# A change to a kernel

A Trainium2 kernel in raw Bass. Each change is traced through the code before it is run; then its result is given, and at the end why.

## The inputs

The reference program's inputs, by name, type and shape:

~~~text
L0_attn_x: float32 [1, 8192, 512]
L0_attn_W_q: float32 [512, 512]
L0_attn_W_k: float32 [512, 512]
L0_attn_W_v: float32 [512, 512]
L0_attn_W_o: float32 [512, 512]
L0_attn_beta_param: float32 [16]
L0_ffn_attention_mask: float32 [4, 1, 2048, 2048]
L0_ffn_position_ids: int32 [4, 2048]
L0_ffn_router_w: float32 [512, 1]
L0_ffn_router_b: float32 [1]
L0_ffn_wq: float32 [512, 512]
L0_ffn_wk: float32 [512, 512]
L0_ffn_wv: float32 [512, 512]
L0_ffn_wo: float32 [512, 512]
L0_ffn_w1: float32 [512, 2048]
L0_ffn_w2: float32 [2048, 512]
L0_ffn_ln1: float32 [512]
L0_ffn_ln2: float32 [512]
~~~

## The kernel

This version passes the check below. Parts that the changes do not touch are left out, as marked.

~~~python
from contextlib import ExitStack
import numpy as np
import concourse.bass as bass
from concourse import mybir
F32 = mybir.dt.float32
F32R = mybir.dt.float32r
BF16 = mybir.dt.bfloat16
I32 = mybir.dt.int32
U32 = mybir.dt.uint32
ALU = mybir.AluOpType
ACT = mybir.ActivationFunctionType
AX = mybir.AxisListType
def alone(eng, sem):
    eng.sem_inc(sem, 1)
P = 128
# ... lines 16 to 21 left out
def infini_attention(nc, x, wqT, wkT, wvT, woT, beta, router_w, router_b, wq_d, wk_d, out, ident, inv, thr, idx,
                     held):
    T, D = x.shape
    H = beta.shape[1]
    DK = D // H
    SEG = 64
    G = D // P
    J = P // DK
    TILES = 2
    SEGS = 4
    BT = TILES * P
    NB = T // BT
    VW = DK + 1
    SCALE = float(DK) ** -0.5
    AHEAD = NB // 2 + 1
    CHOICE = NB // 2
# ... lines 38 to 48 left out
    with ExitStack() as ctx:
        def sb(name, shape, dt=F32):
            return ctx.enter_context(nc.sbuf_tensor(name, shape, dt))
        def sem(name):
            return ctx.enter_context(nc.semaphore(name))
# ... lines 54 to 56 left out
        wv, wo = [(sb(f"{n}_high", [P, G, D], F32R), sb(f"{n}_low", [P, G, D], F32R)) for n in ("wv", "wo")]
# ... lines 58 to 80 left out
        xnT = (sb("xnT_high", [P, G, BT], F32R), sb("xnT_low", [P, G, BT], F32R))
        QT = sb("QT", [P, 2, G, BT])
        KT = sb("KT", [P, 2, G, BT])
        SQT = sb("SQT", [P, 2, G, BT])
        SKT = sb("SKT", [P, G, BT])
        ET = sb("ET", [P, 2, 2, BT])
        RT = sb("RT", [P, 2, 2, BT])
        SK = sb("SK", [P, 2, TILES, D])
# ... lines 89 to 99 left out
        Pq = sb("Pq", [P, G, J, SEG])
        PT = sb("PT", [P, G, 2 * P])
        rl = sb("rl", [P, J, G])
        w1 = sb("w1", [P, J, G])
        T1 = sb("T1", [P, D])
        T2 = sb("T2", [P, D])
        As = sb("As", [P, D])
        AT = (sb("AT_high", [P, G, P], F32R), sb("AT_low", [P, G, P], F32R))
# ... lines 108 to 111 left out
        before = sb("before", [P, P])
# ... lines 113 to 132 left out
        kk = sb("kk", [P, 1])
        digit = sb("digit", [P, 1])
        lim = sb("lim", [P, 1])
# ... lines 136 to 141 stand in the diff
        at_slot = junk[:, :].rearrange("p (j q) -> p j q", q=Q)
        number = rw[:, :].bitcast(BF16).rearrange("p (j a q) -> p j a q", a=2, q=Q)
        units = T2[:, :].bitcast(U32)
        proj = [ctx.enter_context(nc.psum_tensor(f"proj{i}", [P, 512], F32)) for i in range(2)]
        S = ctx.enter_context(nc.psum_tensor("S", [P, J, 512], F32))
        AB = ctx.enter_context(nc.psum_tensor("AB", [P, 2, 2, G, 2, DK], F32))
# ... lines 148 to 156 left out
        s_ah = sem("s_ah")
# ... lines 158 to 182 left out
        s_S = sem("s_S")
        s_sub = sem("s_sub")
        s_exp = sem("s_exp")
        s_ptp = sem("s_ptp")
        s_pt = sem("s_pt")
        s_pv = sem("s_pv")
# ... lines 189 to 192 left out
        s_am = sem("s_am")
        s_t2 = sem("s_t2")
        s_t1 = sem("s_t1")
        s_as = sem("s_as")
        s_od = sem("s_od")
        s_of = sem("s_of")
        ORDER = (["AST1", "OUT1", "KT0", "KT1", "V1", "SK1", "DEN", "OUT0"],
# ... lines 200 to 202 left out
        def order(m, b):
            skip = ()
            if m == 0:
                skip = ("AST1", "OUT1")
# ... lines 207 to 213 stand in the diff
            return n + 1 if n < NUMBERS else n
        def use(name, m):
# ... lines 216 to 222 stand in the diff
            return b, m * len(ORDER[b]) + (before + ORDER[b].index(name))
        def take(eng, name, m):
            b, k = use(name, m)
# ... lines 226 to 238 left out
        PAIRS = NB // 2 - 1
# ... lines 240 to 243 left out
        def _(sp):
# ... lines 245 to 251 left out
            def shift_v(m, p):
                moved(sp, "V1", m)
                for src, dst in halves:
                    sp.dma_start(VS[dst:dst + SEG, p, :, :, :], DV[src:src + SEG, p, :, 1, :, :]).then_inc(s_vs[p], 16)
# ... lines 256 to 262 left out
            def half(m, p, first=False, ln=True, stage1=True):
                if ln:
                    sp.wait_ge(s_xu, m + 1)
                    sp.dma_start(xin[:, p, :, :], x_t[m + 2]).then_inc(s_x[p], 16)
                if not first:
                    store(m - 1, m * 2 - 2, 0, "OUT0")
                    store(m, m * 2 - 1, 1, "OUT1")
                if m == NB - 2:
                    sp.wait_ge(s_xu, NB)
                    next_weight(KEY, wk_d)
                    got(sp, "XT1", NB - 3)
                    next_weight(QUERY, wq_d)
                if stage1:
                    shift_v(m, 1 - p)
                if AHEAD + m + 1 < NB:
                    sp.wait_ge(s_e, m + 1)
                    sp.dma_start(xe[:, :, :], x_t[AHEAD + m + 1]).then_inc(s_xe, 16)
# ... lines 280 to 290 left out
            sp.wait_ge(s_od, 32 * NB)
        @block.gpsimd
        def _(pool):
            pool.sem_inc(s_as, 1)
# ... lines 295 to 318 left out
            for q in (0, SEG):
# ... lines 320 to 322 left out
                pool.affine_select(out=causal[q:q + SEG, :], in_=causal[q:q + SEG, :], compare_op=ALU.is_ge,
                                   fill=NEG, base=0, pattern=[[-1, SEG]], channel_multiplier=1).then_inc(s_c0, 1)
                step += 1
                pool.wait_ge(s_c0, step)
            for j in range(J):
                pool.memset(headmask[DK * j:DK * j + DK, j:j + 1], 1.0).then_inc(s_c0, 1)
# ... lines 329 to 332 left out
            pool.dma_start(rw[:, :], router_w.rearrange("d a -> a d").broadcast_to([P, D])).then_inc(s_rows, 16)
# ... lines 334 to 346 left out
            pool.affine_select(out=before[:, :], in_=before[:, :], compare_op=ALU.is_gt, fill=0.0,
                               base=0, pattern=[[1, P]], channel_multiplier=-1).then_inc(s_k, 1)
            pool.wait_ge(s_k, 1)
# ... lines 350 to 356 stand in the diff
                    rows(m * 2 + a, m, a)
            half(0)
            half(1)
            for i in range(1, PAIRS):
                half(i * 2)
                half(i * 2 + 1)
            half(NB - 2)
            half(NB - 1)
        @block.scalar
        def _(act):
            def copy(dst, src):
                return act.activation(dst, src, ACT.Copy)
# ... lines 369 to 373 left out
            def next_high(n):
                act.wait_ge(s_cw[n], 16)
                copy((key_high, query_high)[n], next_raw[n]).then_inc(s_ch, 1)
            def xT(m, name, k):
                bank, _ = got(act, f"{name}{k}", m)
                copy(xnT[0][:, 2 * k:2 * k + 2, :], bank[:, :].rearrange("p (c t) -> p c t", c=2)).then_inc(s_xh, 1)
            def feature(m, k, name, raw, pn, scale, s_used):
                bank, free = got(act, f"{name}{k}", m)
# ... lines 382 to 385 left out
                act.activation(ET[:, k, :, :], v, ACT.Exp)
                act.activation(RT[:, k, :, :], v, ACT.Relu).then_inc(free, 1)
            def v_tile(m, pn, a):
                bank, free = got(act, f"V{a}", m)
                copy(DV[:, pn, a, 1, :, 0:DK], bank[:, :].rearrange("p (h d) -> p h d", h=H)).then_inc(free, 1)
            def sk_tile(m, pn, a):
                bank, free = got(act, f"SK{a}", m)
                copy(SK[:, pn, a, :], bank[:, :]).then_inc(free, 1)
# ... lines 394 to 413 stand in the diff
                if stage1:
# ... lines 415 to 423 stand in the diff
                neg_a(m, 1)
                a_t(m, 0)
                prob(m, 1)
                if stage1:
                    feature(m, 1, "KT", KT, pn, 1.0, (s_sq, m * 2 + 4))
                p_turned(m, 1)
                if stage1:
                    v_tile(m, pn, 0)
                    v_tile(m, pn, 1)
                if stage1:
                    sk_tile(m, pn, 0)
                    sk_tile(m, pn, 1)
                if ln:
                    xT(m, "XT", 0)
                if stage1:
                    den_rows(m)
                if ln:
                    xT(m, "XT", 1)
# ... lines 442 to 448 left out
            act.activation(be[:, :], bt[:, :], ACT.Exp, scale=-1.0).then_inc(s_be, 1)
            feature(None, 1, "QT", QT, 0, SCALE, None)
            high_w(3)
            for k in range(2):
                feature(None, k, "KT", KT, 0, 1.0, (s_sq, k + 1))
# ... lines 454 to 461 left out
            half(0, 0, first=True)
            half(1, 1)
            for i in range(1, PAIRS):
# ... lines 465 to 472 stand in the diff
            def link(ins):
                done[0] += 1
                ins.then_inc(s_dve, 1)
# ... lines 476 to 527 left out
            def offer(n):
                if n == SIGN:
                    link(dve.tensor_scalar(wcol[:, :], wcol[:, :], rb[:, 0:1], None, ALU.add))
                    count(wcol[:, :], 0.0, ALU.is_ge, gt[:, :])
                elif n < LEVEL:
                    b, c = STEPS[n - DIGITS]
                    link(dve.tensor_scalar(step[:, 0:c], lane[:, 1:1 + c], float(2 ** b), None, ALU.mult))
                    link(dve.tensor_tensor(cand[:, 0:c], step[:, 0:c], cur[:, 0:1].broadcast_to([P, c]),
                                           ALU.bitwise_or))
                    h = hit[:, 0:c * NT].rearrange("p (c n) -> p c n", n=NT)
                    link(dve.tensor_tensor(h, bm(y[:, :], c), bc(cand[:, 0:c].bitcast(F32), NT), ALU.is_ge))
                elif n == NUMBERS:
                    link(dve.tensor_tensor(at_slot, bc(slot[:, :], Q), bm(lane[:, 0:Q], NT), ALU.is_equal))
                elif n >= LIST:
                    j = slice((n - LIST) * PART, (n - LIST + 1) * PART)
                    dve.tensor_tensor(at_line, bc(line[:, j], P), bm(lane[:, :], PART), ALU.is_equal).then_inc(s_cnt, 1)
# ... lines 544 to 563 left out
            def accept(m):
                n = m - CHOICE
                if n == NUMBERS:
                    return
                dve.wait_ge(s_tot, offers(n))
                dve.wait_ge(s_na, m * 2 + 2)
                if n == SIGN:
                    link(dve.tensor_scalar(flag[:, :], CN[:, 0:1], float(K), None, ALU.is_ge))
                    link(dve.tensor_scalar(sign[:, :], flag[:, :], 2.0, -1.0, ALU.mult, ALU.add))
                    link(dve.tensor_scalar(kk[:, :], flag[:, :], float(K) - KNEG, KNEG, ALU.mult, ALU.add))
                    link(dve.tensor_scalar(y[:, :], wcol[:, :], sign[:, 0:1], None, ALU.mult))
                elif n < LEVEL:
                    b, c = STEPS[n - DIGITS]
                    link(dve.scalar_tensor_tensor(out=pick[:, 0:c], in0=CN[:, 0:c], scalar=kk[:, 0:1],
                                                  in1=oneT[:, 0:c], op0=ALU.is_ge, op1=ALU.mult,
                                                  accum_out=digit[:, 0:1]))
                    link(dve.tensor_scalar(keep[:, :], digit[:, :], float(2 ** b), None, ALU.mult))
                    link(dve.tensor_tensor(cur[:, :], cur[:, :], keep[:, :], ALU.bitwise_or))
                    if n == LEVEL - 1:
                        link(dve.tensor_tensor(thr[:, :], cur[:, :].bitcast(F32), sign[:, :], ALU.mult))
                elif n == LEVEL:
                    link(dve.tensor_scalar(lim[:, :], CN[:, 0:1], -1.0, float(K - 1), ALU.mult, ALU.add))
                    before_each()
                    link(dve.scalar_tensor_tensor(out=y[:, :], in0=spot[:, :], scalar=lim[:, 0:1], in1=eq[:, :],
                                                  op0=ALU.is_lt, op1=ALU.mult))
                    link(dve.tensor_tensor(chosen[:, :], gt[:, :], y[:, :], ALU.add))
                    dve.sem_inc(s_cnt, 1)
                elif n == CHOSEN:
                    before_each()
                    link(dve.tensor_scalar(away[:, :], chosen[:, :], -BIG, BIG, ALU.mult, ALU.add))
                    link(dve.tensor_tensor(spot[:, :], spot[:, :], chosen[:, :], ALU.mult))
                    link(dve.tensor_tensor(spot[:, :], spot[:, :], away[:, :], ALU.add))
                    link(dve.tensor_scalar(line[:, :], spot[:, :], 1.0 / Q, -0.5 + 0.5 / Q, ALU.mult, ALU.add))
                    link(dve.tensor_scalar(line[:, :], line[:, :], ROUND, -ROUND, ALU.add, ALU.add))
                    link(dve.scalar_tensor_tensor(out=slot[:, :], in0=line[:, :], scalar=-float(Q), in1=spot[:, :],
                                                  op0=ALU.mult, op1=ALU.add))
                elif n == LIST:
                    link(dve.tensor_copy(listed[:, :], CN[:, 0:2 * Q]))
                else:
                    link(dve.tensor_tensor(listed[:, :], CN[:, 0:2 * Q], listed[:, :], ALU.add))
                if m == NB - 1:
                    link(dve.tensor_tensor(entry[:, :], listed[:, 0:Q], listed[:, Q:2 * Q], ALU.add))
                    link(dve.scalar_tensor_tensor(out=entry[:, Q - 1:Q], in0=bottom[:, :], scalar=entry[:, 0:1],
                                                  in1=entry[:, Q - 1:Q], op0=ALU.mult, op1=ALU.add))
                    link(dve.tensor_copy(idx[:, :], entry[:, :]))
# ... lines 609 to 623 left out
            def next_low():
                dve.wait_ge(s_ch, 1)
                dve.tensor_tensor(key_low, next_raw[KEY], key_high.bitcast(F32), ALU.subtract).then_inc(s_cl, 1)
            def low_x(m, n2, name, k):
                bank, free = got(dve, f"{name}{k}", m)
# ... lines 629 to 639 stand in the diff
                                         op0=ALU.min, op1=ALU.add).then_inc(s_done, 1)
            def z_chain(n, n2, pn):
                dve.wait_ge(s_sk, n2 + 2)
                link(dve.tensor_reduce(ksum[:, :, :], SKT[:, :, :].rearrange("p g (s t) -> p g s t", s=SEGS),
# ... lines 644 to 647 left out
                for g in range(G):
                    ins = dve.tensor_tensor(Zbd[:, pn, g, 0:SEGS * J].rearrange("p (s j) -> p s j", j=J),
                                            bc(Z[:, pn, 0:SEGS, g], J), bm(headmask[:, :], SEGS), ALU.mult)
                ins.then_inc(s_zbd, 1)
                link(dve.tensor_copy(M[:, pn * SEGS:pn * SEGS + SEGS, :, DK], Z[:, pn, 0:SEGS, :]))
            def denominators(m, n2, pn):
# ... lines 654 to 657 left out
                for a in range(TILES):
                    for b in range(2):
                        r = slice(b * SEG, b * SEG + SEG)
                        o = (2 * a + b) * J
                        ins = dve.tensor_scalar(dst[r, a, :, :], rows[r, a, :, o:o + J], 1e-6, None, ALU.add)
# ... lines 663 to 665 left out
            def previous_values(m, pn):
                for a in range(TILES):
                    moved(dve, f"SK{a}", m)
                    dve.scalar_tensor_tensor(
                        out=DV[:, pn, a, 0, :, 0:DK], in0=SK[:, pn, a, :].rearrange("p (h d) -> p h d", h=H),
                        scalar=-1.0,
                        in1=rden[:, pn, a * H:a * H + H].rearrange("p (h o) -> p h o", o=1).broadcast_to([P, H, DK]),
# ... lines 673 to 683 stand in the diff
                b = sg % 2
                o = (m % 2) * SEGS + sg
                o_next = o + 1 if sg < SEGS - 1 else (1 - m % 2) * SEGS
# ... lines 687 to 709 stand in the diff
                bank, free = got(dve, f"OUT{a}", h)
                dve.tensor_tensor(xu[:, p, a, :], bank[:, :], xu[:, p, a, :], ALU.add).then_inc(free, 1)
            def router(p, col):
                for a in range(TILES):
# ... lines 714 to 722 stand in the diff
                less_max(m, 0)
                if not first:
                    out_rows(m - 1, m * 2 - 2, pn, 0)
                previous_values(None if m == 0 else m - 1, p)
                if not first:
                    low_a(m, m * 2 - 1, 1)
                if stage1:
                    sigma(m, "QT", 0, SQT[:, pn, 0:2, :], s_sq)
                if look:
                    ahead_moments(m)
                if choice:
                    offer(m - CHOICE)
                if not first:
                    out_rows(m, m * 2 - 1, pn, 1)
                m_next(m, 0)
                softmax_part(m, 0)
                if first:
# ... lines 740 to 742 left out
                if choice:
                    offer_sum(m - CHOICE)
                if not first and stage1:
                    moved(dve, "OUT1", m)
                memory_part(m, p, 0)
                m_next(m, 1)
                if ln:
                    statistics(i + 1, p)
# ... lines 751 to 758 stand in the diff
                if stage1:
                    sigma(m, "KT", 0, SKT[:, 0:2, :], s_sk)
                if ln:
                    deviation(2 * TILES if look else TILES)
                if choice:
                    accept(m)
                if stage1:
                    sigma(m, "KT", 1, SKT[:, 2:4, :], s_sk)
                    z_chain(m + 1, n2, pn)
                m_next(m, 2)
                softmax_part(m, 1)
                if ln:
# ... lines 771 to 794 left out
            def low_w(n):
# ... lines 796 to 798 left out
                dve.tensor_tensor(low[:, :, :].rearrange("p c n -> p (c n)"),
                                  raw[:, :, :, :].rearrange("p a b n -> p (a b n)"),
                                  high[:, :, :].rearrange("p c n -> p (c n)").bitcast(F32),
                                  ALU.subtract).then_inc(s_wl, 1)
# ... lines 803 to 818 left out
            sigma(None, "QT", 1, SQT[:, 0, 2:4, :], s_sq)
            normalise(1, 1)
            sigma(None, "KT", 0, SKT[:, 0:2, :], s_sk)
            sigma(None, "KT", 1, SKT[:, 2:4, :], s_sk)
# ... lines 823 to 829 left out
            half(0, 0, 0, first=True)
            half(1, 0, 1)
            for i in range(1, PAIRS):
# ... lines 833 to 842 stand in the diff
                if k == 0:
                    pe.wait_ge(s_ln, n + 1)
                bank, full = take(pe, f"{name}{k}", m)
                for c in range(2):
                    for a in range(TILES):
                        o = c * BT + a * P
                        ch = 2 * k + c
                        ins = pe.transpose(bank[:, o:o + P], xn[:, pn, a, ch * P:ch * P + P], ident[:, :])
                ins.then_inc(full, 1)
            PARTS = ((0, 0), (0, 1), (1, 0))
# ... lines 853 to 873 left out
            def values(m, a, parts=range(3)):
                bank, full = take(pe, f"V{a}", m)
                for n in parts:
                    hx, hw = PARTS[n]
# ... lines 878 to 882 left out
            def sk_rows(m, n2, a):
                if a == 0:
                    pe.wait_ge(s_sk, n2 + 2)
                bank, full = take(pe, f"SK{a}", m)
                for g in range(G):
                    ins = pe.transpose(bank[:, g * P:g * P + P], SKT[:, g, a * P:a * P + P], ident[:, :])
# ... lines 889 to 895 left out
            def den_transposes(m):
                moved(pe, "DEN", m)
                if m is not None:
                    pe.wait_ge(s_m, m * SEGS + 4)
# ... lines 900 to 907 stand in the diff
                              causal[r, :].rearrange("p (o k) -> p o k", o=1).broadcast_to([SEG, G, SEG]),
                              start=True, stop=False, skip_group_check=True)
            def scores(p, a, b):
                t = a * P + b * SEG
                for g in range(G):
                    for j in range(J):
                        q = slice(DK * j, DK * j + DK)
                        o = a * 256 + g * SEG
                        ins = pe.matmul(S[b * SEG:b * SEG + SEG, j, o:o + SEG], QT[q, p, g, t:t + SEG],
                                        KT[q, p, g, t:t + SEG], start=False, stop=(g == G - 1),
                                        skip_group_check=True)
                if b == 1:
                    ins.then_inc(s_S, 1)
# ... lines 921 to 936 left out
            def a_and_b(m, p, a):
                if a == 0:
                    pe.wait_ge(s_dsk, m * 2 + 2)
                pe.wait_ge(s_m, m * SEGS + 2 * a + 1)
                if a == 1 and m >= CHOICE and m - CHOICE != NUMBERS:
                    sums(m)
                alone(pe, s_alone_pe)
                for g in range(G):
                    for j in range(J):
                        h = g * J + j
                        for b in range(2):
                            t = slice(b * SEG, b * SEG + SEG)
                            ins = pe.matmul(AB[DK * j:DK * j + DK, b, 0, g, :, :], SK[t, p, a, h * DK:h * DK + DK],
                                            DV[t, p, a, :, h, 0:DK], start=g == 0, stop=g == G - 1,
                                            skip_group_check=True)
                ins.then_inc(s_ab, 1)
            def t_times_m(m, sg):
                b = sg % 2
                pe.wait_ge(s_na, m * 2 + sg // 2 + 1)
                pe.wait_ge(s_m, m * SEGS + sg + 1)
                alone(pe, s_alone_pe)
                for g in range(G):
                    for j in range(J):
                        q = slice(DK * j, DK * j + DK)
# ... lines 961 to 973 stand in the diff
                            q = slice(DK * j, DK * j + DK)
# ... lines 975 to 990 stand in the diff
                for g in range(G):
                    for j in range(J):
                        h = g * J + j
                        e = j % 2
                        k = slice(e * SEG, e * SEG + SEG)
                        for b in range(2):
# ... lines 997 to 1022 stand in the diff
                    as_transposes(m, m * 2 - 1, 1)
                a_and_b(m, p, 0)
                p_transposes(m, 0)
                if not first:
                    out_proj(m, 1)
                t_times_m(m, 0)
                pv(m, mh, p, 0)
                if stage1:
                    feature(m, "QT", wq, 1)
                memory(m, p, 0)
                t_times_m(m, 1)
                if stage1:
                    feature(m, "KT", wk, 0)
# ... lines 1036 to 1046 left out
                pv(m, mh, p, 1)
                if stage1:
                    values(m, 1)
                if stage1:
                    sk_rows(m, n2, 0)
                memory(m, p, 1)
                if stage1:
                    sk_rows(m, n2, 1)
                if ln:
                    x_transposes(m, m + 2, p, "XT", 0)
                t_times_m(m, 3)
                if stage1:
                    denominators(m, n, pn)
# ... lines 1060 to 1065 stand in the diff
                out_proj(m, 0)
            pe.wait_ge(s_const, 1)
            x_transposes(None, 0, 0, "XF", 0)
            x_transposes(None, 0, 0, "XF", 1)
            feature(None, "QT", wq, 0, split=0)
            feature(None, "QT", wq, 1)
            feature(None, "KT", wk, 0, split=1)
            feature(None, "KT", wk, 1)
# ... lines 1074 to 1081 left out
            mask(0, 0)
            scores(0, 0, 0)
            x_transposes(None, 1, 1, "XT", 1)
            scores(0, 0, 1)
            half(0, 0, 0, first=True)
            half(1, 0, 1)
            for i in range(1, PAIRS):
# ... lines 1089 to 1097 stand in the diff
    for _ in range(steps):
        link(dve.scalar_tensor_tensor(out=t, in0=y, scalar=-0.5, in1=y, op0=ALU.mult, op1=ALU.mult))
        link(dve.tensor_tensor(t, t, v, ALU.mult))
        link(dve.scalar_tensor_tensor(out=y, in0=t, scalar=1.5, in1=y, op0=ALU.add, op1=ALU.mult))
def rotation_steps(DK):
    return np.float32(1.0) / np.float32(10000.0) ** (np.arange(0, DK, 2, dtype=np.float32) / np.float32(DK))
def feed_forward(nc, x, maskT, positions, router_w, router_b, wq_d, wv_d, wo_d, w1_d, w2_d, ln1, ln2, ident, inv, thr, idx,
                 held,
                 out, cols_dram):
    D = x.shape[1]
    F = w1_d.shape[1]
    C = maskT.shape[0]
    H, DK = 16, 32
    Q = idx.shape[1]
    K = Q * P
    G = D // P
    J = P // DK
# ... lines 1115 to 1124 left out
    with ExitStack() as ctx:
        def sb(name, shape, dt=F32, c=ctx):
            return c.enter_context(nc.sbuf_tensor(name, shape, dt))
        def sem(name, c=ctx):
            return c.enter_context(nc.semaphore(name))
# ... lines 1130 to 1134 left out
        l1 = sb("ln", [P, D])
# ... lines 1136 to 1145 left out
        V = sb("V2", [P, Q, D], c=mid)
# ... lines 1147 to 1150 left out
        with ExitStack() as c1:
# ... lines 1152 to 1181 left out
            bank = [c1.enter_context(nc.psum_tensor(f"fb{i}", [P, 512], F32)) for i in range(6)]
# ... lines 1183 to 1224 left out
            def _(sp):
                sp.dma_start(l1[:, :], ln1.broadcast_to([P, D])).then_inc(s_l1, 16)
                for n, d in enumerate((wq_d, wv_d)):
                    sp.dma_start(raw[n], d.rearrange("(c p) n -> p c n", p=P)).then_inc(s_wd[n], 16)
                sp.dma_start(rw[:, :], router_w.rearrange("d a -> a d").broadcast_to([P, D])).then_inc(s_rw, 16)
# ... lines 1230 to 1342 left out
            def _(dve):
# ... lines 1344 to 1396 left out
                def scaled(t):
# ... lines 1398 to 1401 left out
                    dve.scalar_tensor_tensor(out=hn[:, :], in0=xs[:, t, :], scalar=mv[:, t, 0:1], in1=l1[:, :],
                                             op0=ALU.subtract, op1=ALU.mult).then_inc(s_hn, 1)
                def query_low():
                    dve.wait_ge(s_wd[0], 16)
                    dve.tensor_tensor(qlow[:, :, :], raw[0], high[QUERY].bitcast(F32), ALU.subtract).then_inc(s_low, 1)
                def value_low():
                    dve.wait_ge(s_high, 1)
                    dve.tensor_tensor(vlow[:, :, :], raw[1], vhigh[:, :, :].bitcast(F32), ALU.subtract).then_inc(s_low, 1)
                def low_h(t):
                    dve.wait_ge(s_hh, t + 1)
                    dve.tensor_tensor(hnT[1][:, :, :], bank[0][:, :].rearrange("p (g k) -> p g k", g=G),
                                      hnT[0][:, :, :].bitcast(F32), ALU.subtract).then_inc(s_hl, 1)
# ... lines 1414 to 1438 left out
                for t in range(Q):
# ... lines 1440 to 1442 left out
                    if t == LAST:
                        dve.wait_ge(s_q0h, 1)
                        dve.tensor_tensor(qst[:, :, 2:4, :], stacked(qrow[:, 0, :]), qst[:, :, 0:2, :].bitcast(F32),
                                          ALU.subtract).then_inc(s_q0l, 1)
                    dve.wait_ge(s_kh, t + 1)
                    dve.wait_ge(s_r, 2 * t + 1)
                    dve.tensor_tensor(kst[:, :, 1:4:2, :], stacked(krow[:, :]), kst[:, :, 0:4:2, :].bitcast(F32),
                                      ALU.subtract).then_inc(s_kl, 1)
# ... lines 1451 to 1472 left out
            def _(pe):
                PARTS = ((0, 0), (1, 0), (0, 1))
# ... lines 1475 to 1549 left out
        with ExitStack() as c2_:
            wo = sb("wo2", [P, G, D], c=c2_)
# ... lines 1552 to 1555 left out
            SLOTS = 5
            PTs = sb("PTs", [P, SLOTS, Q, P], c=c2_)
# ... lines 1558 to 1581 left out
            s_pv = sem("s_pv2", c2_)
# ... lines 1583 to 1597 left out
            def read_before(eng, t, h):
                n = t * H + h - SLOTS
                if n >= 0:
                    eng.wait_ge(s_pv, n // 4 + 1)
# ... lines 1602 to 1607 left out
            def _(sp):
                sp.dma_start(wo[:, :, :], wo_d.rearrange("(c p) n -> p c n", p=P)).then_inc(s_w, 16)
                sp.dma_start(l2[:, :], ln2.broadcast_to([P, D])).then_inc(s_l2, 16)
# ... lines 1611 to 1627 left out
            def _(act):
# ... lines 1629 to 1633 left out
                def take_o(t, g):
                    act.wait_ge(s_pv, t * G + (g + 1))
# ... lines 1636 to 1690 left out
            def _(dve):
# ... lines 1692 to 1701 left out
                def stack(t):
                    dve.wait_ge(s_qh, t + 1)
                    alone(dve, s_alone)
                    dve.tensor_tensor(qst[:, :, 2:4, :], q_rows(t), qst[:, :, 0:2, :].bitcast(F32),
                                      ALU.subtract).then_inc(s_ql, 1)
# ... lines 1707 to 1779 left out
            def _(pe):
# ... lines 1781 to 1799 left out
                def values(t, g, part):
# ... lines 1801 to 1810 left out
                    if part == 1:
                        ins.then_inc(s_pv, 1)
# ... lines 1813 to 1892 left out
class Up:
    EARLY = 6
    SLOTS = 4
# ... lines 1896 to 1898 left out
    PARTS = ((0, 0), (0, 1), (1, 0))
    def __init__(self, nc, ctx, big, small, fin, x1T, hidden_banks, w1_d, w2_d):
        F = w1_d.shape[1]
        self.G = fin.shape[2] // P
        self.D = fin.shape[2]
        self.NT = 2 * P
        self.PAIRS = F // P // 2
        half = big.shape[1] // 2
# ... lines 1907 to 1909 left out
        half = small.shape[1] // 2
# ... lines 1911 to 1917 left out
        def sem(name):
            return ctx.enter_context(nc.semaphore(name))
# ... lines 1920 to 1946 left out
        before = [k for k in range(n) if self.SLOT[k] == self.SLOT[n]]
# ... lines 1948 to 1953 left out
    def low(self, dve, n):
        dve.wait_ge(self.s_wh, n + 1)
        h, l = self.parts(n)
        dve.tensor_tensor(l, self.place(n), h.bitcast(F32), ALU.subtract).then_inc(self.s_wl, 1)
    def high_x(self, act, u):
        if u > 0:
            act.wait_ge(self.s_h, u * self.PAIRS)
        act.activation(self.xT[0], self.x1T[:, :, u * self.NT:u * self.NT + self.NT], ACT.Copy).then_inc(self.s_xh, 1)
    def low_x(self, dve, u):
        dve.wait_ge(self.s_xh, u + 1)
        dve.tensor_tensor(self.xT[1], self.x1T[:, :, u * self.NT:u * self.NT + self.NT], self.xT[0].bitcast(F32),
                          ALU.subtract).then_inc(self.s_xl, 1)
# ... lines 1966 to 1981 left out
def mlp(nc, up, rest, fin, wsel, idx, held, out):
    Q = rest.shape[1]
    D = rest.shape[2]
# ... lines 1985 to 1987 left out
    PAIRS = up.PAIRS
    FC = 2 * PAIRS
    PARTS = up.PARTS
    FIRST = 3
    with ExitStack() as ctx:
        def sb(name, shape, dt=F32):
            return ctx.enter_context(nc.sbuf_tensor(name, shape, dt))
        def sem(name):
            return ctx.enter_context(nc.semaphore(name))
# ... lines 1997 to 2050 left out
        def _(dve):
# ... lines 2052 to 2055 left out
            def final(u):
                dve.wait_ge(s_y, (u + 1) * PAIRS)
# ... lines 2058 to 2061 left out
            for n in range(U * PAIRS):
# ... lines 2063 to 2073 left out
                dve.tensor_tensor(gT[1][:, n % 4, :, :], g, gT[0][:, n % 4, :, :].bitcast(F32),
                                  ALU.subtract).then_inc(s_gl, 1)
# ... lines 2076 to 2084 left out
        def _(pool):
            pool.wait_ge(up.s_wl, 2 * PAIRS)
# ... lines 2087 to 2098 left out
def build(nc, x, wqT, wkT, wvT, woT, beta, maskT, positions, router_w, router_b, wq, wk, wv, wo, w1, w2, ln1, ln2,
          out):
    T = x.shape[0]
    K = T // 8
    cols_dram = nc.dram_tensor("mask_columns", [maskT.shape[0], K], F32, kind="Internal").ap()
    with ExitStack() as ctx:
        ident = ctx.enter_context(nc.sbuf_tensor("ident", [P, P], F32))
# ... lines 2106 to 2117 left out
KEY, QUERY, VALUE = 0, 1, 2
# ... lines 2119 to 2143 left out
    args.append(nc.dram_tensor("out_rows", rows, F32, kind="ExternalOutput").ap())
# ... lines 2145 to 2147 left out
~~~

## The check

Each version is built for the chip and then run in the instruction-level simulator with its race detector on. The run must end, and the outputs must be finite and agree with the reference within bounds. A version can fail by a data race, a semaphore race, a deadlock, NaN or inf, wrong values, a read of memory that it has not written, or a refusal by the build. The simulator fills memory that was never written with NaN and refuses most reads of bytes that still belong to an earlier tile.

## Change 1, to the kernel above

~~~diff
--- before.py
+++ after.py
@@ -136,6 +136,14 @@
         cur = sb("cur", [P, 1], I32)
         keep = sb("keep", [P, 1], I32)
         next_raw = [t[:, :, :, :].rearrange("p a b n -> p (a b) n") for t in (xin, xn)]
+        Pqs = (Pq[:, :, :, :], ET[:, :, :, :].rearrange("p a b t -> p (a b t)")
+               .rearrange("p (g j k) -> p g j k", g=G, j=J))
+        PTs = (PT[:, :, :], RT[:, :, :, :].rearrange("p a b t -> p (a b) t"))
+        spare = QT[:, 0, :, :].rearrange("p g t -> p (g t)")
+        T1s = (T1[:, :], spare[:, 0:D])
+        T2s = (T2[:, :], spare[:, D:2 * D])
+        Ass = (As[:, :], KT[:, 0, :, :].rearrange("p g t -> p (g t)")[:, 0:D])
+        ATs = (tuple(t[:, :, :] for t in AT), tuple(t[:, :, 0:P] for t in xnT))
         away, line, slot = eq, tot, run
         hit = xe[:, :, :].rearrange("p a n -> p (a n)")
         at_line = hit.bitcast(BF16).rearrange("p (j l) -> p j l", j=PART)
@@ -207,7 +215,7 @@
             if m == NB - 2:
                 skip = ("XT0", "XT1")
             if m >= NB - 1:
-                return [u for u in ORDER[b] if u in (("AST1", "OUT1") if m == NB else STAGE2)]
+                return [["OUT1"], ["AST1"]][b] if m == NB else [u for u in ORDER[b] if u in STAGE2]
             return [u for u in ORDER[b] if u not in skip]
         STAGE2 = ("AST0", "OUT0", "AST1", "OUT1")
         def offers(n):
@@ -216,7 +224,7 @@
             if m is None:
                 b = 0 if name in FIRST[0] else 1
                 return b, FIRST[b].index(name)
-            b = 0 if name in ORDER[0] else 1
+            b = 0 if name in ORDER[0] and (name, m) != ("AST1", NB) else 1
             if isinstance(m, int):
                 return b, len(FIRST[b]) + sum(len(order(k, b)) for k in range(m)) + order(m, b).index(name)
             before = len(FIRST[b]) + len(order(0, b)) - len(ORDER[b])
@@ -350,7 +358,8 @@
             def rows(n2, m, a):
                 pool.wait_ge(s_t2, n2 + 2)
                 pool.wait_ge(s_t1, n2 + 2)
-                pool.tensor_tensor(As[:, :], T1[:, :], T2[:, :], ALU.add).then_inc(s_as, 1)
+                k = a if m == NB - 1 else 0
+                pool.tensor_tensor(Ass[k], T1s[k], T2s[k], ALU.add).then_inc(s_as, 1)
                 pool.wait_ge(s_as, n2 + 2)
             def half(m):
                 for a in range(TILES):
@@ -394,20 +403,33 @@
             def den_rows(m):
                 bank, free = got(act, "DEN", m)
                 copy(DT[:, :], bank[:, 0:BT]).then_inc(free, 1)
-            def prob(m, a):
+            def prob(m, a, k=0):
                 act.wait_ge(s_sub, m * 2 + (a + 1))
-                act.activation(Pq[:, :, :, :], Pq[:, :, :, :], ACT.Exp).then_inc(s_exp, 1)
-            def p_turned(m, a):
-                act.wait_ge(s_ptp, m * 2 + (a + 1))
-                copy(PT[:, :, :], S[:, :, a * 256:a * 256 + 256]).then_inc(s_pt, 1)
+                act.activation(Pqs[k], Pqs[k], ACT.Exp).then_inc(s_exp, 1)
+            def p_turned(m, a, k=0, both=False):
+                act.wait_ge(s_ptp, m * 2 + (2 if both else a + 1))
+                copy(PTs[k], S[:, :, a * 256:a * 256 + 256]).then_inc(s_pt, 1)
             def neg_a(m, a):
                 act.wait_ge(s_ab, m * 2 + (a + 1))
                 copy(NA[:, :, :, :], AB[:, :, 0, :, 0, :]).then_inc(s_na, 1)
-            def a_t(h, a):
+            def a_t(h, a, k=0):
                 bank, _ = got(act, f"AST{a}", h)
-                copy(AT[0][:, :, :], bank[:, :].rearrange("p (g t) -> p g t", g=G)).then_inc(s_ah, 1)
-            def half(m, p, first=False, ln=True, stage1=True):
+                copy(ATs[k][0], bank[:, :].rearrange("p (g t) -> p g t", g=G)).then_inc(s_ah, 1)
+            def last(m):
+                neg_a(m, 0)
+                prob(m, 0)
+                a_t(m, 1)
+                prob(m, 1, 1)
+                p_turned(m, 0, 0, True)
+                p_turned(m, 1, 1, True)
+                neg_a(m, 1)
+                for n in (KEY, QUERY):
+                    next_high(n)
+                a_t(m, 0)
+                a_t(NB, 1, 1)
+            def half(m, p, first=False, ln=True):
                 pn = 1 - p
+                stage1 = True
                 prob(m, 0)
                 if not first:
                     a_t(m, 1)
@@ -415,9 +437,6 @@
                     feature(m, 0, "QT", QT, pn, SCALE, (s_sk, m * 2 + 1))
                 neg_a(m, 0)
                 p_turned(m, 0)
-                if not stage1:
-                    for n in (KEY, QUERY):
-                        next_high(n)
                 if stage1:
                     feature(m, 1, "QT", QT, pn, SCALE, (s_sk, m * 2 + 2))
                     feature(m, 0, "KT", KT, pn, 1.0, (s_sq, m * 2 + 3))
@@ -465,8 +484,7 @@
                 half(i * 2, 0)
                 half(i * 2 + 1, 1)
             half(NB - 2, 0, ln=False)
-            half(NB - 1, 1, ln=False, stage1=False)
-            a_t(NB, 1)
+            last(NB - 1)
         @block.vector
         def _(dve):
             done = [0]
@@ -629,11 +647,11 @@
                 dve.wait_ge(s_xh, n2 + (k + 1))
                 dve.tensor_tensor(xnT[1][:, 2 * k:2 * k + 2, :], bank[:, :].rearrange("p (c t) -> p c t", c=2),
                                   xnT[0][:, 2 * k:2 * k + 2, :].bitcast(F32), ALU.subtract).then_inc(free, 1)
-            def low_a(h, n, a):
+            def low_a(h, n, a, k=0):
                 bank, free = got(dve, f"AST{a}", h)
                 dve.wait_ge(s_ah, n + 1)
-                dve.tensor_tensor(AT[1][:, :, :], bank[:, :].rearrange("p (g t) -> p g t", g=G),
-                                  AT[0][:, :, :].bitcast(F32), ALU.subtract).then_inc(free, 1)
+                dve.tensor_tensor(ATs[k][1], bank[:, :].rearrange("p (g t) -> p g t", g=G),
+                                  ATs[k][0].bitcast(F32), ALU.subtract).then_inc(free, 1)
             def sigma(m, name, k, dst, s_done):
                 moved(dve, f"{name}{k}", m)
                 dve.scalar_tensor_tensor(out=dst, in0=ET[:, k, :, :], scalar=1.0, in1=RT[:, k, :, :],
@@ -673,11 +691,13 @@
                         op0=ALU.mult, op1=ALU.mult).then_inc(s_dsk, 1)
             def s_half(a):
                 return S[:, :, a * 256:a * 256 + 256].rearrange("p j (g k) -> p j g k", g=G)
-            def row_max(m, a):
-                dve.wait_ge(s_S, m * 2 + (a + 1))
+            def row_max(m, a, both=False):
+                dve.wait_ge(s_S, m * 2 + (2 if both else a + 1))
+                if both and a == 1:
+                    dve.wait_ge(s_sub, m * 2 + 1)
                 link(dve.tensor_reduce(mx[:, :, :], s_half(a), AX.X, ALU.max))
-            def less_max(m, a):
-                dve.tensor_tensor(Pq[:, :, :, :].rearrange("p g j k -> p j g k"), s_half(a),
+            def less_max(m, a, k=0):
+                dve.tensor_tensor(Pqs[k].rearrange("p g j k -> p j g k"), s_half(a),
                                   mx[:, :, :].rearrange("p j (g o) -> p j g o", o=1).broadcast_to([P, J, G, SEG]),
                                   ALU.subtract).then_inc(s_sub, 1)
             def m_next(m, sg):
@@ -687,23 +707,29 @@
                 dve.wait_ge(s_tm, m * SEGS + (sg + 1))
                 dve.tensor_tensor(M[:, o_next, :, 0:DK], AB[:, b, 0, :, 1, :], M[:, o, :, 0:DK],
                                   ALU.add).then_inc(s_m, 1)
-            def softmax_part(m, a):
-                dve.wait_ge(s_pv, m * 2 + (a + 1))
-                dve.wait_ge(s_as, m * 2 + a + 1)
+            def softmax_part(m, a, k=0, both=False):
+                dve.wait_ge(s_pv, m * 2 + (2 if both else a + 1))
+                if k == 0:
+                    dve.wait_ge(s_as, m * 2 + a + 1)
+                else:
+                    dve.wait_ge(s_t1, m * 2 + a + 1)
                 O = S[:, :, a * 256:a * 256 + G * VW].rearrange("p j (g d) -> p j g d", g=G)
                 link(dve.reciprocal(rl[:, :, :].rearrange("p j (g o) -> p j g o", o=1), O[:, :, :, DK:VW]))
                 link(dve.tensor_tensor(w1[:, :, :], rl[:, :, :], omb[:, :, :], ALU.mult))
-                dve.tensor_tensor(T1[:, :].rearrange("p (g j d) -> p j g d", g=G, j=J), O[:, :, :, 0:DK],
+                dve.tensor_tensor(T1s[k].rearrange("p (g j d) -> p j g d", g=G, j=J), O[:, :, :, 0:DK],
                                   w1[:, :, :].rearrange("p j (g o) -> p j g o", o=1).broadcast_to([P, J, G, DK]),
                                   ALU.mult).then_inc(s_t1, 1)
-            def memory_part(m, p, a):
-                dve.wait_ge(s_am, m * 2 + (a + 1))
-                R = S[:, :, (1 - a) * 256:(1 - a) * 256 + G * VW].rearrange("p j (g d) -> p j g d", g=G)
+            def memory_part(m, p, a, k=0, both=False):
+                dve.wait_ge(s_am, m * 2 + (2 if both else a + 1))
+                if k > 0:
+                    dve.wait_ge(s_t2, m * 2 + a + 1)
+                o = (a if both else 1 - a) * 256
+                R = S[:, :, o:o + G * VW].rearrange("p j (g d) -> p j g d", g=G)
                 link(dve.tensor_scalar(dq[:, :, :].rearrange("p j (g o) -> p j g o", o=1), R[:, :, :, DK:VW], 1e-6, None,
                                        ALU.add))
                 link(dve.reciprocal(dq[:, :, :], dq[:, :, :]))
                 link(dve.tensor_tensor(w2[:, :, :], dq[:, :, :], betas[:, :].rearrange("p (g j) -> p j g", j=J), ALU.mult))
-                dve.tensor_tensor(T2[:, :].rearrange("p (g j d) -> p j g d", g=G, j=J), R[:, :, :, 0:DK],
+                dve.tensor_tensor(T2s[k].rearrange("p (g j d) -> p j g d", g=G, j=J), R[:, :, :, 0:DK],
                                   w2[:, :, :].rearrange("p j (g o) -> p j g o", o=1).broadcast_to([P, J, G, DK]),
                                   ALU.mult).then_inc(s_t2, 1)
             def out_rows(h, n, p, a):
@@ -714,9 +740,34 @@
                     link(dve.tensor_tensor_reduce(junk[:, :], xn[:, p, a, :], rw[:, :], 1.0, 0.0, ALU.mult, ALU.add,
                                                   wt[:, a:a + 1]))
                 link(dve.tensor_copy(col, wt[:, :]))
-            def half(m, i, p, first=False, ln=True, stage1=True):
+            def last(m, p):
                 pn = 1 - p
-                n2 = (m + 1) * 2 if stage1 else None
+                previous_values(m - 1, p)
+                row_max(m, 0, True)
+                less_max(m, 0)
+                out_rows(m - 1, m * 2 - 2, pn, 0)
+                row_max(m, 1, True)
+                less_max(m, 1, 1)
+                low_a(m, m * 2 - 1, 1)
+                m_next(m, 0)
+                offer(m - CHOICE)
+                m_next(m, 1)
+                out_rows(m, m * 2 - 1, pn, 1)
+                m_next(m, 2)
+                softmax_part(m, 0, 0, True)
+                softmax_part(m, 1, 1, True)
+                memory_part(m, p, 0, 0, True)
+                memory_part(m, p, 1, 1, True)
+                accept(m)
+                next_low()
+                low_a(m, m * 2, 0)
+                low_a(NB, m * 2 + 1, 1, 1)
+                out_rows(m, m * 2, p, 0)
+                out_rows(NB, m * 2 + 1, p, 1)
+            def half(m, i, p, first=False, ln=True):
+                pn = 1 - p
+                stage1 = True
+                n2 = (m + 1) * 2
                 look = AHEAD + m < NB
                 choice = m >= CHOICE
                 row_max(m, 0)
@@ -751,8 +802,6 @@
                 if stage1:
                     residual(pn, m)
                     sigma(m, "QT", 1, SQT[:, pn, 2:4, :], s_sq)
-                if not stage1:
-                    next_low()
                 row_max(m, 1)
                 less_max(m, 1)
                 low_a(m, m * 2, 0)
@@ -833,10 +882,7 @@
                 half(i * 2, i, 0)
                 half(i * 2 + 1, i, 1)
             half(NB - 2, PAIRS, 0, ln=False)
-            half(NB - 1, PAIRS, 1, ln=False, stage1=False)
-            out_rows(NB - 1, 2 * NB - 2, 1, 0)
-            low_a(NB, 2 * NB - 1, 1)
-            out_rows(NB, 2 * NB - 1, 1, 1)
+            last(NB - 1, 1)
         @block.tensor
         def _(pe):
             def x_transposes(m, n, pn, name, k):
@@ -900,8 +946,9 @@
                 for c in range(TILES):
                     ins = pe.transpose(DN[:, c * P:c * P + P], DT[:, c * P:c * P + P], ident[:, :])
                 ins.then_inc(s_dnt, 1)
-            def mask(m, a):
-                pe.wait_ge(s_t2, m * 2 + a + 1)
+            def mask(m, a, waited=False):
+                if not waited:
+                    pe.wait_ge(s_t2, m * 2 + a + 1)
                 for j in (0, 2, 1, 3):
                     r = slice((j // 2) * SEG, (j // 2) * SEG + SEG)
                     pe.matmul(S[:, j, a * 256:a * 256 + 256].rearrange("p (g k) -> p g k", g=G), identb[r, :],
@@ -961,13 +1008,13 @@
                         ins = pe.matmul(AB[q, b, 0, g, 1, :], NA[q, b, g, :], M[q, (m % 2) * SEGS + sg, g, 0:DK], start=False,
                                         stop=g == G - 1, skip_group_check=True)
                 ins.then_inc(s_tm, 1)
-            def memory(m, p, a):
+            def memory(m, p, a, both=False):
                 if a == 0:
                     pe.wait_ge(s_sq, m * 2 + 2)
                 pe.wait_ge(s_m, m * SEGS + 2 * a + 2)
-                pe.wait_ge(s_t1, m * 2 + a + 2)
+                pe.wait_ge(s_t1, m * 2 + (3 if both else a + 2))
                 for g in range(G):
-                    o = (1 - a) * 256 + g * VW
+                    o = (a if both else 1 - a) * 256 + g * VW
                     for b in range(2):
                         t = a * P + b * SEG
                         for j in range(J):
@@ -975,16 +1022,18 @@
                             ins = pe.matmul(S[b * SEG:b * SEG + SEG, j, o:o + VW], SQT[q, p, g, t:t + SEG],
                                             M[q, p * SEGS + 2 * a + b, g, :], start=True, stop=True)
                 ins.then_inc(s_am, 1)
-            def p_transposes(m, a):
+            def p_transposes(m, a, k=0, both=False):
                 pe.wait_ge(s_exp, m * 2 + (a + 1))
+                if both:
+                    pe.wait_ge(s_sub, m * 2 + 2)
                 for g in range(G):
                     for e in range(2):
                         o = a * 256 + e * P
                         ins = pe.transpose(S[:, g, o:o + P],
-                                           Pq[:, g, 2 * e:2 * e + 2, :].rearrange("p j k -> p (j k)"), ident[:, :])
+                                           Pqs[k][:, g, 2 * e:2 * e + 2, :].rearrange("p j k -> p (j k)"), ident[:, :])
                 ins.then_inc(s_ptp, 1)
-            def pv(m, mh, p, a):
-                pe.wait_ge(s_pt, m * 2 + (a + 1))
+            def pv(m, mh, p, a, n=0, both=False):
+                pe.wait_ge(s_pt, m * 2 + (2 if both else a + 1))
                 if a == 0:
                     pe.wait_ge(s_vs[p], (mh + 1) * 32)
                 alone(pe, s_alone_pe)
@@ -997,26 +1046,45 @@
                             t = (j // 2) * P + b * SEG
                             v = DV[k, p, a, 1, h, :] if e == b else VS[k, p, a, h, :]
                             ins = pe.matmul(S[b * SEG:b * SEG + SEG, j, a * 256 + g * VW:a * 256 + g * VW + VW],
-                                            PT[k, g, t:t + SEG], v, start=True, stop=True)
+                                            PTs[n][k, g, t:t + SEG], v, start=True, stop=True)
                 ins.then_inc(s_pv, 1)
-            def as_transposes(h, n, a):
+            def as_transposes(h, n, a, k=0):
                 pe.wait_ge(s_as, n + 2)
                 bank, full = take(pe, f"AST{a}", h)
                 for g in range(G):
-                    ins = pe.transpose(bank[:, g * P:g * P + P], As[:, g * P:g * P + P], ident[:, :])
+                    ins = pe.transpose(bank[:, g * P:g * P + P], Ass[k][:, g * P:g * P + P], ident[:, :])
                 ins.then_inc(full, 1)
-            def out_proj(h, a):
+            def out_proj(h, a, k=0):
                 moved(pe, f"AST{a}", h)
                 bank, full = take(pe, f"OUT{a}", h)
                 for n, (ha, hw) in enumerate(PARTS):
                     for g in range(G):
-                        ins = pe.matmul(bank[:, :], AT[ha][:, g, :], wo[hw][:, g, :], start=n + g == 0,
+                        ins = pe.matmul(bank[:, :], ATs[k][ha][:, g, :], wo[hw][:, g, :], start=n + g == 0,
                                         stop=n == 2 and g == G - 1)
                 ins.then_inc(full, 1)
-            def half(m, mh, p, first=False, ln=True, stage1=True):
+            def last(m, mh, p):
+                a_and_b(m, p, 0)
+                as_transposes(m, m * 2 - 1, 1)
+                t_times_m(m, 0)
+                p_transposes(m, 0, 0, True)
+                p_transposes(m, 1, 1, True)
+                out_proj(m, 1)
+                t_times_m(m, 1)
+                a_and_b(m, p, 1)
+                pv(m, mh, p, 0, 0, True)
+                t_times_m(m, 2)
+                pv(m, mh, p, 1, 1, True)
+                memory(m, p, 0, True)
+                memory(m, p, 1, True)
+                as_transposes(m, m * 2, 0)
+                as_transposes(NB, m * 2 + 1, 1, 1)
+                out_proj(m, 0)
+                out_proj(NB, 1, 1)
+            def half(m, mh, p, first=False, ln=True):
                 pn = 1 - p
-                n = m + 1 if stage1 else None
-                n2 = (m + 1) * 2 if stage1 else None
+                stage1 = True
+                n = m + 1
+                n2 = (m + 1) * 2
                 if stage1:
                     feature(m, "QT", wq, 0, ("XT", None if m == 0 else m - 1))
                 if not first:
@@ -1060,6 +1128,10 @@
                     mask(m + 1, 0)
                     scores(pn, 0, 0)
                     scores(pn, 0, 1)
+                    if m == NB - 2:
+                        mask(m + 1, 1, True)
+                        scores(pn, 1, 0)
+                        scores(pn, 1, 1)
                     den_transposes(m)
                 if ln:
                     x_transposes(m, m + 2, p, "XT", 1)
@@ -1089,9 +1161,7 @@
                 half(i * 2, i, 0)
                 half(i * 2 + 1, i, 1)
             half(NB - 2, PAIRS, 0, ln=False)
-            half(NB - 1, PAIRS, 1, ln=False, stage1=False)
-            as_transposes(NB, 2 * NB - 1, 1)
-            out_proj(NB, 1)
+            last(NB - 1, PAIRS, 1)
 def rsqrt(dve, link, y, v, t, steps=3, guess=True):
     if guess:
         link(dve.tensor_scalar(y.bitcast(I32), v.bitcast(I32), -0.5, MAGIC, ALU.mult, ALU.add))
~~~

### Trace

**Step 1, hunks in order.**
- Second slots: Pqs[1] on ET, PTs[1] on RT, T1s[1]/T2s[1] on QT[:,0], Ass[1] on KT[:,0], ATs[1] on xnT[.., 0:P].
- order/use: for m == NB, OUT1 stays in proj bank 0 and AST1 moves to bank 1.
- Pool rows: slot a when m == NB-1.
- Scalar: k/both arguments, new `last`.
- Vector: the same, with new `last`. `offer_sum` is absent from it and `next_low` is later.
- Tensor: `mask(..., True)` and tile-1 scores move to the end of half NB-2. New `last`, without t_times_m(m, 3).

**Step 2, shapes.** G = 4, J = 4, DK = 32 follow from D = 512 and the 16 heads of beta. ET holds 2·2·256 = 1024 floats and Pq 4·4·64 = 1024. RT viewed [P,4,256] equals PT. QT[:,0] holds 1024, split 0:512 and 512:1024, so T1s[1] and T2s[1] are disjoint. xnT and AT are both F32R; the slice [P,4,128] keeps partitions on dim 0. No new allocation.

**Step 3, early tile-1 scores.** Write m = NB-1. Is S columns 256:512 free when `mask(m, 1, True)` skips its wait? The preceding mask(m,0) waits s_t2 >= 2m+1. Pool's `s_t2, n2 + 2` shows a base of one, so this is after both memory_parts of half NB-2. The softmax read of columns 256:512 was already required by memory(m-1,1), through `pe.wait_ge(s_t1, ...)`. The new start=True clears written-bits over the bank, including tile 0's columns, but those sums are finished and the PSUM page says data stay. Scores tile 1 then add to the mask. Each mask row half contains row group j of the same bank, so neighbours share array rows.

**Step 4, S bank conflicts in `last`.** S has four banks, each holding both tiles, so every phase must cover both.
- row_max waits s_S >= 2m+2: both score sets are complete.
- p_transposes(0) waits s_exp >= 2m+1 and s_sub >= 2m+2: both DVE reads are done.
- p_turned waits s_ptp >= 2m+2, and pv waits s_pt >= 2m+2.
- softmax_part waits s_pv >= 2m+2; memory waits s_t1 >= 2m+3, both softmax reads.
- memory_part waits s_am >= 2m+2.

Each change of engine has a complete-pair wait, and `o = (a if both else 1 - a) * 256` agrees in writer and reader. pv and memory use different row groups on one bank, but the s_t1 wait separates them.

**Step 5, AB banks.** AB[:, b] is 512 floats, one bank per b. a_and_b(m,0) waits s_dsk >= 2m+2 and s_m >= 4m+1. t_times(0) waits s_na >= 2m+1. t_times(1) waits s_m >= 4m+2. a_and_b(m,1) waits s_m >= 4m+3, so m_next(1) has read t_times(1)'s result. t_times(2) waits s_na >= 2m+2 and s_m >= 4m+3. memory(1) needs s_m >= 4m+4, given by m_next(2). The fourth update produces a segment nobody reads. NA is overwritten by neg_a(m,1) only after s_ab 2m+2, which follows t_times(1).

**Step 6, reused buffers.** m is odd, so p = 1 and slot 0 of QT/KT was last read by the scores of NB-2, long before DVE passes s_pv or Pool passes s_t2. ET: sigma on DVE waited for ACT through `moved`; the KT sigmas are then awaited by z_chain's s_sk wait before less_max(1,1) writes. RT: ACT writes after s_ptp 2m+2, which follows s_sub 2m+2, after those sigmas. xnT: a_t(NB,1,1) follows AST1's full increment, issued by PE after all feature and value matmuls, and matmuls complete in program order.

**Step 7, scratch and pairs.** Does tile 1 overwrite mx, rl, w1, dq or w2 early? row_max(1) waits s_sub 2m+1, softmax k=1 waits s_t1 2m+2, memory_part k=1 waits s_t2 2m+2. Each is tile 0's last reader. As[0] is rewritten after s_t2, hence after s_am, after PE's as_transposes(m,1). AT[0] is rewritten after AST0 is full, which follows out_proj(m,1).

**Step 8, proj order.** PE takes bank 0 as AST1(m), OUT1(m), OUT0(m), OUT1(NB) and, from ORDER[0], order gives the same. Bank 1 gets AST0(m), AST1(NB); ORDER[1] is left out, but AST0 is not in ORDER[0]. low_a's s_ah limits are 2m, 2m+1, 2m+2, matching a_t's order in ACT. Final SP stores are left out; their index comes from `use`.

**Step 9, deadlock walk.** PE a_and_b(0) needs previous_values, DVE's first call. PE's AST1 needs OUT0(m-1) freed, after less_max(0), already fed. PE's p_transposes(0) needs less_max(1,1), before DVE's low_a wait. p_transposes(1) needs prob(1), after a_t(m,1), whose transposes PE issued earlier. out_proj(m,1) needs low_a(m,1). DVE then takes m_next(0), offer, m_next(1); PE's sums comes after t_times(1). ACT's p_turned pair precedes neg_a(1), whose a_and_b PE issues before pv. accept waits s_na 2m+2 and s_tot, already issued. next_low needs next_high, before a_t(m,0). No cycle.

**Step 10, missing offer_sum.** Does the last offer need it? accept's `if m == NB - 1` adds up listed, so n is in the LIST range. There `offer` itself increments s_cnt on the at_line comparison. A second increment would break one-per-n counting. The body is left out, but nothing printed needs it here. accept now reads CN after m_next(2), when PE has left AB.

**Step 11, previous_values first.** It formerly followed row_max's link; now it follows half NB-2 directly, reading rden. The Vector page warns that a same-engine read-after-write needs a wait. denominators' closing lines (663 to 665) and the lines after its call are left out, so this ordering cannot be seen. DV slot 1's old reader, a_and_b two halves back, is behind the s_tm waits in m_next.

**Step 12, moved weight work.** next_high and next_low only move later. key_high's storage is left out; it was filled mid-half while slot-1 QT/KT and SQT were live. No printed conflict with the new aliases.

**Step 13, weighing.** No printed line gives a failure. The riskiest new access is the tile-0 transposes into S banks still holding tile-1 scores, closed by `pe.wait_ge(s_sub, m * 2 + 2)`. The residual risk is a race on rden or on an unseen alias. The forecast is a pass.

Verdict before the run: it passes the check (chance of passing: 77 in 100).

### Result

The version passed the check. It also gave the right result on a Trainium2 chip.

## Why change 1 passed

A near version deadlocked:

~~~text
DeadlockException: Deadlock detected!
simulate(): machine quiescent with 23 timeline(s) still parked — deadlock:
  core 0 I-2442: parked on SemWait { wait: SyncWait { sync_type: semaphore, id: 124, ant_name: Some("s_full0"), wait_mode: sem_ge_imm, wait_value: Some(253), wait_reg: None }, receive_overhead_ns: 8 }
  core 0 I-25684: parked on SemWait { wait: SyncWait { sync_type: semaphore, id: 126, ant_name: Some("s_free0"), wait_mode: sem_ge_imm, wait_value: Some(252), wait_reg: None }, receive_overhead_ns: 29 }
[cut]
~~~

From that version to this one:

~~~diff
--- before.py
+++ after.py
@@ -418,6 +418,6 @@
             def last(m):
                 neg_a(m, 0)
+                prob(m, 0)
                 a_t(m, 1)
-                prob(m, 0)
                 prob(m, 1, 1)
                 p_turned(m, 0, 0, True)
@@ -746,8 +746,8 @@
                 row_max(m, 0, True)
                 less_max(m, 0)
+                out_rows(m - 1, m * 2 - 2, pn, 0)
                 row_max(m, 1, True)
                 less_max(m, 1, 1)
                 low_a(m, m * 2 - 1, 1)
-                out_rows(m - 1, m * 2 - 2, pn, 0)
                 m_next(m, 0)
                 offer(m - CHOICE)
~~~

The tightest place is the opening of the Vector `last`. PE's `as_transposes(m, m * 2 - 1, 1)` takes proj bank 0 for AST1. `ORDER[0]` begins with AST1 and ends with OUT0, so the use before it is OUT0 of m-1, and that bank is freed only by the Vector `out_rows(m - 1, m * 2 - 2, pn, 0)`. The Vector `low_a(m, m * 2 - 1, 1)` in turn waits, through `got`, for that AST1 to be full. So `out_rows` must stand before `low_a`, as it does here.

The near version has `low_a` first. It also has the Scalar `a_t(m, 1)` before `prob(m, 0)`; that call waits for the same fill but frees no bank, and nothing before PE's AST1 needs that `prob`, so this second difference does not make the cycle. Vector then waits for AST1 to be full, PE waits for the bank to be freed, and the freeing instruction sits behind Vector's own wait. The message fits: one instruction is parked on `s_full0` at 253, another on `s_free0` at 252. The numbers fit one use of bank 0: its reader wants it filled, its taker wants the use before freed. The message does not name the engines; 25684 is likely PE, 2442 likely Vector or Scalar.

The rule comes from the code: in-order queues sharing a bank by counts. The message confirms the cycle. This version passed in the simulator and was right on the chip.

The trace in hindsight. The forecast was right. Step 9 decided it: "PE's AST1 needs OUT0(m-1) freed, after less_max(0)" is the edge that the near version breaks, and it places the freeing call ahead of the `low_a` wait. Step 8's bank order, AST1 then OUT1 then OUT0, supports it.

Step 13 named the S transposes as the riskiest access; the near run shows a tighter place. Steps 8, 10, 11 and 12 rested partly on left-out lines: `ORDER[1]`, `offer_sum` and the place of CN, the end of `denominators`, and key_high's storage. The pass settles those doubts for the simulated run, and the right chip result agrees.

To carry over. When a reordered tail lets two engines share a rotating PSUM bank, find for each wait on a bank's next fill the call that frees its previous use; where that call is on the waiting engine's own queue, check that it stands earlier there.
